# A change to a kernel

A Trainium2 kernel in Tile for eight cores. Each change is traced through the code before it is run; then its result is given, and at the end why.

## The inputs

From the reference program:

~~~python
kernel_name = 'mk_macaron_d2_jaxref_r8_4f1001'
~~~

The reference program's inputs, by name, type and shape, before any split over the cores:

~~~text
L0_attn_hidden_states: bfloat16 [4, 1024, 256]
L0_attn_Wq: bfloat16 [2048, 256]
L0_attn_bq: bfloat16 [2048]
L0_attn_Wk: bfloat16 [512, 256]
L0_attn_bk: bfloat16 [512]
L0_attn_Wv: bfloat16 [512, 256]
L0_attn_bv: bfloat16 [512]
L0_attn_Wo: bfloat16 [256, 2048]
L0_ffn_weight: bfloat16 [256, 256]
L0_ffn_bias: bfloat16 [256]
L1_attn_w_qkv: bfloat16 [256, 6144]
L1_attn_w_out: bfloat16 [2048, 256]
L1_ffn_Wr: bfloat16 [256, 1]
L1_ffn_br: bfloat16 [1]
L1_ffn_W1: bfloat16 [256, 1024]
L1_ffn_b1: bfloat16 [1024]
L1_ffn_W2: bfloat16 [1024, 256]
L1_ffn_b2: bfloat16 [256]
~~~

## The kernel

This version passes the check below.

~~~python
from concourse import mybir, bass
from concourse.kernels.custom_comms.operand import DstId, get_peer_info, remote_transfer
from concourse.libnrt import PhysicalAddress
from concourse.masks import make_identity
from concourse.replica_groups import logical_to_physical_core_id
F32 = mybir.dt.float32
BF = mybir.dt.bfloat16
HF = mybir.dt.float16
AF = mybir.ActivationFunctionType
OP = mybir.AluOpType
AX = mybir.AxisListType
MAGIC = 12582912.0
POOL = mybir.EngineType.Pool
SC = 1.0 / 128.0**0.5
LO_SUM, HI_SUM = 1e-25, 1e30
def input_shard_spec():
    return {
        "L0_attn_hidden_states": (("core_a", "core_b"), "hbm", None),
        "L1_attn_w_out": ("hbm", None),
    }
def kernel(tc, ins, outs):
    nc = tc.nc
    ins = {k: v.ap() for k, v in ins.items()}
    V, S, G, PE = nc.vector, nc.scalar, nc.gpsimd, nc.tensor
    with (
        tc.sbuf_pool(name="wp", bufs=1) as wp,
        tc.sbuf_pool(name="rot", bufs=2) as rot,
        tc.psum_pool(name="pm", bufs=4) as psM,
    ):
        bpc = tc.sbuf_pool(name="bp", bufs=1)
        bp = bpc.__enter__()
        pqc = tc.psum_pool(name="pq", bufs=4)
        psQ = pqc.__enter__()
        def mid(dt=F32):
            return psM.tile([128, 512 if dt == F32 else 1024], dt, name="mid")
        x_in = ins["L0_attn_hidden_states"].flatten().rearrange("(p j f) -> p j f", p=128, j=4)
        xin = wp.tile([128, 4, 256], BF, name="xin")
        nc.sync.dma_start(out=xin[:, 0:2], in_=x_in[:, 0:2])
        nc.scalar.dma_start(out=xin[:, 2:4], in_=x_in[:, 2:4])
        wfn = bp.tile([128, 2, 256], BF, name="wfn")
        nc.gpsimd.dma_start(out=wfn[:], in_=ins["L0_ffn_weight"].rearrange("(k p) d -> p k d", p=128))
        bfr = wp.tile([1, 256], BF, name="bfr")
        nc.scalar.dma_start(out=bfr[:], in_=ins["L0_ffn_bias"].unsqueeze(0))
        def load(pool, name, shape, src, tag=None):
            t = pool.tile(shape, BF, name=name, tag=tag or name)
            nc.sync.dma_start(out=t[:], in_=src)
            return t
        wkn = load(bp, "wkn", [128, 4, 256], ins["L0_attn_Wk"].rearrange("(k p) d -> p k d", p=128))
        wvn = load(bp, "wvn", [128, 4, 256], ins["L0_attn_Wv"].rearrange("(k p) d -> p k d", p=128))
        bkr = load(bp, "bkr", [128, 512], ins["L0_attn_bk"].unsqueeze(0).to_broadcast([128, 512]))
        bvr = load(bp, "bvr", [128, 512], ins["L0_attn_bv"].unsqueeze(0).to_broadcast([128, 512]))
        smalls = load(wp, "smalls", [16, 128], ins["L0_attn_bq"].rearrange("(k p) -> k p", p=128))
        wqn = load(bp, "wqn", [128, 16, 256], ins["L0_attn_Wq"].rearrange("(k p) d -> p k d", p=128), tag="t8b")
        won = load(bp, "won", [128, 2, 2048], ins["L0_attn_Wo"].rearrange("(k p) d -> p k d", p=128), tag="t8")
        smallb1 = load(wp, "smallb1", [8, 128], ins["L1_ffn_b1"].rearrange("(k p) -> k p", p=128))
        smallwr = load(wp, "smallwr", [2, 128], ins["L1_ffn_Wr"].rearrange("(k p) o -> k (p o)", p=128))
        brr = load(wp, "brr", [1, 1], ins["L1_ffn_br"].unsqueeze(0))
        b2r = load(wp, "b2r", [1, 256], ins["L1_ffn_b2"].unsqueeze(0))
        w1 = load(wp, "w1", [128, 2, 1024], ins["L1_ffn_W1"].rearrange("(k p) d -> p k d", p=128))
        w2 = load(wp, "w2", [128, 8, 256], ins["L1_ffn_W2"].rearrange("(k p) d -> p k d", p=128))
        wqkv = wp.tile([128, 2, 3, 1024], BF, name="wqkv")
        half = nc.sync.partition_id() % 2
        for k in range(2):
            for c in range(3):
                nc.sync.dma_start(
                    out=wqkv[:, k, c, :],
                    in_=ins["L1_attn_w_qkv"][k * 128 : (k + 1) * 128, bass.ds(half * 1024 + c * 2048, 1024)],
                )
        wout = load(wp, "wout", [128, 8, 256], ins["L1_attn_w_out"].rearrange("(k p) d -> p k d", p=128))
        idb = wp.tile([128, 128], BF, name="idb")
        make_identity(nc, idb[:])
        nhalf = wp.tile([128, 8], F32, name="nhalf")
        G.memset(nhalf[:], -0.5)
        idh = wp.tile([128, 128], HF, name="idh")
        G.tensor_copy(idh[:], idb[:])
        onesf = wp.tile([128, 128], F32, name="onesf")
        G.memset(onesf[:], 1.0)
        onesb = wp.tile([128, 128], BF, name="onesb")
        G.memset(onesb[:], 1.0)
        ones128 = wp.tile([128, 128], BF, name="ones128")
        G.memset(ones128[:], 1.0 / 128.0)
        warmr = wp.tile([128, 512], BF, name="warmr")
        G.memset(warmr[:], 0.5)
        phalf = wp.tile([128, 1], F32, name="phalf")
        G.memset(phalf[:], 0.5)
        econst = wp.tile([128, 4], F32, name="econst")
        G.memset(econst[:], 2.718281828459045)
        magic = wp.tile([128, 1], F32, name="magic")
        G.memset(magic[:], MAGIC)
        kvrecv = wp.tile([128, 516], F32, name="kvrecv")
        lcD = wp.tile([128, 2, 8], F32, name="lcD")
        lcF = wp.tile([128, 2, 8], F32, name="lcF")
        esD = wp.tile([128, 2], F32, name="esD")
        esF = wp.tile([128, 2], F32, name="esF")
        yTall = wp.tile([128, 2, 2, 512], HF, name="yTall")
        precv = wp.tile([128, 4, 256], F32, name="precv")
        ev = wp.tile([128, 4, 8, 256], BF, name="ev")
        def ln_stats(x, pre=None, post=None):
            st = rot.tile([128, 4, 6], F32, name="st")
            mv = rot.tile([128, 4, 2], F32, name="mv")
            ve = rot.tile([128, 4], F32, name="ve")
            rstd = rot.tile([128, 4], F32, name="rstd")
            def finish(j0):
                V.tensor_scalar(ve[:, j0 : j0 + 2].unsqueeze(2), mv[:, j0 : j0 + 2, 1:2], 1e-5, None, op0=OP.add)
                G.tensor_tensor(rstd[:, j0 : j0 + 2], ve[:, j0 : j0 + 2], nhalf[:, 0:2], op=OP.pow)
            with tc.manual_schedule(engines={mybir.EngineType.DVE}):
                if pre:
                    pre(0)
                    pre(1)
                V.bn_stats(st[:, 0, :], x[:, 0, :])
                V.bn_stats(st[:, 1, :], x[:, 1, :])
                if pre:
                    pre(2)
                else:
                    V.bn_stats(st[:, 2, :], x[:, 2, :])
                V.bn_aggr(mv[:, 0, :], st[:, 0, :])
                V.bn_aggr(mv[:, 1, :], st[:, 1, :])
                if pre:
                    pre(3)
                    finish(0)
                    V.bn_stats(st[:, 2, :], x[:, 2, :])
                else:
                    finish(0)
                V.bn_stats(st[:, 3, :], x[:, 3, :])
                V.bn_aggr(mv[:, 2, :], st[:, 2, :])
                V.bn_aggr(mv[:, 3, :], st[:, 3, :])
                finish(2)
                if post:
                    post(mv, rstd)
            return mv, rstd
        def warm(bank, n, after=None):
            w = bank()
            lhs = onesb[:, 0:1]
            if after is not None:
                lhs = rot.tile([128, 1], BF, name="tok", bufs=4)[:]
                V.tensor_copy(lhs, after)
            for _ in range(n):
                PE.matmul(w[0:1, 0:512], lhs, warmr[:], start=True, stop=True)
        def ln_T(x, yT, bank=None, n=0, pre=None, tile=None):
            y = rot.tile([128, 4, 256], HF, name="y")
            def post(mv, rstd):
                for j in range(4):
                    V.tensor_scalar(y[:, j, :], x[:, j, :], mv[:, j, 0:1], rstd[:, j : j + 1], op0=OP.subtract, op1=OP.mult)
            mv, rstd = ln_stats(x, pre, post)
            if n:
                warm(bank, n, x[:, 2, 0:1])
            for j in range(4):
                tp = tile() if tile else mid(HF)
                for k in range(2):
                    PE.transpose(tp[:, k * 128 : k * 128 + 128], y[:, j, k * 128 : k * 128 + 128], idh[:])
                S.copy(yT[:, :, j * 128 : j * 128 + 128], tp[:, 0:256].rearrange("p (k t) -> p k t", k=2))
                if n and j % 2:
                    warm(bank, 1 if j == 1 else 2)
            return mv, rstd
        def ffnq_front(x, hook=None, bank=None, wpost=None):
            nmean = rot.tile([128, 4], F32, name="nmean")
            def post(mv, rstd):
                V.tensor_scalar(nmean[:].unsqueeze(2), mv[:, :, 0:1], -1.0, None, op0=OP.mult)
                if wpost:
                    wpost()
            mv, rstd = ln_stats(x, post=post)
            if bank:
                warm(bank, 5, mv[:, 3, 0:1])
            xb = rot.tile([128, 4, 256], F32, name="xb", bufs=1)
            xc = rot.tile([128, 4, 256], F32, name="xc", bufs=1)
            am = rot.tile([128, 4], F32, name="am")
            xs = rot.tile([128, 4], F32, name="xs")
            qs = rot.tile([128, 4], F32, name="qs")
            xq = rot.tile([128, 4, 256], BF, name="xq", bufs=1)
            xqT = rot.tile([128, 4, 256], BF, name="xqT", bufs=1)
            for j0 in (0, 2):
                sl = slice(j0, j0 + 2)
                for j in (j0, j0 + 1):
                    S.activation(xc[:, j, :], x[:, j, :], AF.Identity, bias=nmean[:, j : j + 1])
            if hook:
                hook()
            for j0 in (0, 2):
                sl = slice(j0, j0 + 2)
                V.tensor_reduce(am[:, sl], xc[:, sl, :], axis=AX.X, op=OP.max, apply_absolute_value=True)
                V.tensor_tensor(am[:, sl], am[:, sl], rstd[:, sl], op=OP.mult)
                V.tensor_scalar(xs[:, sl], am[:, sl], 1.0 / 127.0, 1e-12, op0=OP.mult, op1=OP.max)
                V.reciprocal(qs[:, sl], xs[:, sl])
                V.tensor_tensor(qs[:, sl], qs[:, sl], rstd[:, sl], op=OP.mult)
                if bank:
                    warm(bank, 4 if j0 == 0 else 1, qs[:, j0 : j0 + 1])
                for j in (j0, j0 + 1):
                    S.activation(xc[:, j, :], xc[:, j, :], AF.Identity, scale=qs[:, j : j + 1], bias=magic[:])
                    V.tensor_scalar(xq[:, j, :], xc[:, j, :], MAGIC, 127.0, op0=OP.subtract, op1=OP.min)
                G.tensor_tensor(xb[:, sl], x[:, sl], bfb[:].unsqueeze(1).to_broadcast([128, 2, 256]), op=OP.add)
            for j in range(4):
                tp = mid(BF)
                for k in range(2):
                    PE.transpose(tp[:, k * 128 : k * 128 + 128], xq[:, j, k * 128 : k * 128 + 128], idb[:])
                S.copy(xqT[:, j, :], tp[:, 0:256])
            return xqT, xs, xb
        def ffnq_back(xqT, xs, xb):
            xn = rot.tile([128, 4, 256], F32, name="xn", bufs=3)
            for j in range(4):
                ap = mid()
                for i, (k, hl) in enumerate(((0, 0), (1, 0), (0, 1), (1, 1))):
                    PE.matmul(ap[:, 0:256], xqT[:, j, k * 128 : k * 128 + 128], wqT2[:, hl, k, :], start=i == 0, stop=i == 3)
                V.scalar_tensor_tensor(xn[:, j, :], ap[:, 0:256], xs[:, j : j + 1], xb[:, j, :], op0=OP.mult, op1=OP.add)
            return xn
        pe_order = tc.manual_schedule(engines={mybir.EngineType.PE, mybir.EngineType.Activation, POOL})
        pe_order.__enter__()
        bfb = wp.tile([128, 256], F32, name="bfb")
        def bias_half():
            tp = mid()
            PE.matmul(tp[:, 0:256], onesb[0:1, :], bfr[:], start=True, stop=True)
            S.activation(bfb[:], tp[:, 0:256], AF.Copy, scale=0.5)
        wkvT = bp.tile([128, 2, 1024], BF, name="wkvT")
        wqT = bp.tile([128, 2, 2048], BF, name="wqT")
        bq = wp.tile([128, 16], F32, name="bq")
        bq1 = wp.tile([128, 16], F32, name="bq1")
        def tr_kv(kd):
            tp = mid(BF)
            for i in range(8):
                src = wkn if i < 4 else wvn
                PE.transpose(tp[:, i * 128 : i * 128 + 128], src[:, i % 4, kd * 128 : kd * 128 + 128], idb[:])
            S.copy(wkvT[:, kd, :], tp[:])
        def tr_q(q, kd):
            tp = mid(BF)
            for i in range(8):
                PE.transpose(tp[:, i * 128 : i * 128 + 128], wqn[:, q * 8 + i, kd * 128 : kd * 128 + 128], idb[:])
            S.copy(wqT[:, kd, q * 1024 : q * 1024 + 1024], tp[:])
        wam = wp.tile([128, 2], F32, name="wam")
        wsc = wp.tile([128, 2], F32, name="wsc")
        winv = wp.tile([128, 2], F32, name="winv")
        wscH = wp.tile([128, 2], F32, name="wscH")
        wqf = bp.tile([128, 2, 256], F32, name="wqf")
        wqi = bp.tile([128, 2, 256], BF, name="wqi")
        whl = bp.tile([128, 2, 2, 256], BF, name="whl")
        wqT2 = wp.tile([128, 2, 2, 256], BF, name="wqT2")
        def quant_w():
            V.tensor_scalar(wsc[:], wam[:], 1e-8, 1.0 / 127.0, op0=OP.max, op1=OP.mult)
            V.reciprocal(winv[:], wsc[:])
            V.tensor_scalar(wscH[:], wsc[:], 0.5, None, op0=OP.mult)
            bias_half()
            for k in range(2):
                S.activation(wqf[:, k, :], wfn[:, k, :], AF.Identity, scale=winv[:, k : k + 1], bias=magic[:])
        frontA = ffnq_front(
            xin, quant_w, wpost=lambda: V.tensor_reduce(wam[:], wfn[:], axis=AX.X, op=OP.max, apply_absolute_value=True)
        )
        for k in range(2):
            V.tensor_scalar(wqi[:, k, :], wqf[:, k, :], MAGIC, 127.0, op0=OP.subtract, op1=OP.min)
            V.tensor_scalar(whl[:, 0, k, :], wqi[:, k, :], wscH[:, k : k + 1], None, op0=OP.mult)
            V.scalar_tensor_tensor(whl[:, 1, k, :], wqi[:, k, :], wscH[:, k : k + 1], whl[:, 0, k, :], op0=OP.mult, op1=OP.subtract)
        tp = mid(BF)
        for hl in range(2):
            for ko in range(2):
                for kd in range(2):
                    o = hl * 512 + kd * 256 + ko * 128
                    PE.transpose(tp[:, o : o + 128], whl[:, hl, ko, kd * 128 : kd * 128 + 128], idb[:])
        V.tensor_copy(wqT2[:].rearrange("p a b c -> p (a b c)"), tp[:])
        tr_kv(0)
        x = ffnq_back(*frontA)
        tr_kv(1)
        tr_q(0, 0)
        tr_q(0, 1)
        tr_q(1, 0)
        tr_q(1, 1)
        tp = mid(BF)
        PE.transpose(tp[:, 0:16], smalls[:], idb[0:16, 0:16])
        V.tensor_copy(bq[:], tp[:, 0:16])
        V.tensor_scalar(bq1[:], tp[:, 0:16], 1.0, None, op0=OP.add)
        woT = bp.tile([128, 16, 256], BF, name="woT", tag="t8b")
        def tr_o(q, evac):
            tp = mid(BF)
            for i in range(4):
                for ko in range(2):
                    h = q * 4 + i
                    PE.transpose(tp[:, i * 256 + ko * 128 : i * 256 + ko * 128 + 128], won[:, ko, h * 128 : h * 128 + 128], idb[:])
            evac(woT[:, q * 4 : q * 4 + 4, :].rearrange("p a b -> p (a b)"), tp[:])
        tr_o(0, S.copy)
        G.memset(ev[:].bitcast(F32), 0.0)
        rhl = bp.tile([128, 4, 128], BF, name="rhl")
        G.memset(rhl[:], 0.0)
        sel = bp.tile([128, 16, 128], BF, name="sel")
        sel0 = wp.tile([128, 16], BF, name="sel0")
        G.tensor_tensor(sel0[:], idb[:, 0:16], idb[:, 16:32], op=OP.add)
        G.tensor_copy(sel[:], sel0[:].unsqueeze(2).to_broadcast([128, 16, 128]))
        pe_order.__exit__(None, None, None)
        def prep_late():
            brb = wp.tile([128, 1], F32, name="brb")
            tp = mid()
            PE.matmul(tp[:, 0:1], onesb[0:1, :], brr[:], start=True, stop=True)
            S.copy(brb[:], tp[:, 0:1])
            b1 = wp.tile([128, 8], F32, name="b1")
            wrr = wp.tile([128, 2, 128], BF, name="wrr")
            tp = mid(BF)
            PE.transpose(tp[:, 16:24], smallb1[:], idb[0:8, 0:8])
            PE.transpose(tp[:, 24:26], smallwr[:], idb[0:2, 0:2])
            S.copy(b1[:], tp[:, 16:24])
            S.copy(wrr[:], tp[:, 24:26].unsqueeze(2).to_broadcast([128, 2, 128]))
            return brb, b1, wrr
        def prep_shift():
            ssq = wp.tile([128, 2, 2], F32, name="ssq")
            for c in range(2):
                for k in range(2):
                    junk = rot.tile([128, 1024], BF, name="e2")
                    S.activation(junk[:], wqkv[:, k, c, :], AF.Square, bias=zero1[:], accum_out=ssq[:, k, c : c + 1])
            tp = mid()
            for k in range(2):
                PE.matmul(tp[:, 0:2], onesf[:], ssq[:, k, :], start=k == 0, stop=k == 1)
            sst = wp.tile([128, 2], F32, name="sst")
            S.copy(sst[:], tp[:, 0:2])
            negc = wp.tile([128, 1], F32, name="negc")
            G.tensor_tensor(negc[:], sst[:, 0:1], sst[:, 1:2], op=OP.mult)
            G.tensor_tensor(negc[:], negc[:], phalf[:], op=OP.pow)
            G.tensor_scalar(negc[:], negc[:], -3.2 / 1024.0, 0.0, op0=OP.mult, op1=OP.add)
            return negc
        groups = [list(range(8))]
        with tc.collective(
            replica_groups=groups,
            shared_outs=[kvrecv[:], lcD[:], lcF[:], esD[:], esF[:], yTall[:], precv[:], ev[:]],
            sems=11,
        ) as cc:
            def p2p(k, dst, src):
                for arm in tc.SwitchCoreId([POOL], n=128):
                    r = arm.logical % 8
                    peer = PhysicalAddress.from_phys(logical_to_physical_core_id(arm.logical - r + (r ^ 1)))
                    info = get_peer_info(arm.pa, peer)
                    cc.remote_dma_fused(
                        [
                            remote_transfer(
                                dst_ids=[DstId(rid=peer.rid, pnc=peer.pnc)],
                                dma_engine_mask=info.peer_dma_mask,
                                remote_sem=cc.sems[k].sem,
                                src=src,
                                dst=dst,
                            )
                        ]
                    )
                cc.wait_inc(cc.sems[k], 16, acquire=[dst])
            pe_order = tc.manual_schedule(engines={mybir.EngineType.PE})
            pe_order.__enter__()
            yB = bp.tile([128, 2, 512], HF, name="yB")
            ln_T(x, yB)
            sk = bp.tile([128, 4, 512], BF, name="sk")
            vB = bp.tile([128, 4, 512], BF, name="vB")
            sq = bp.tile([128, 16, 512], BF, name="sq")
            def kv_proj(j):
                kp = mid()
                vp = mid()
                for o, pp in ((0, kp), (512, vp)):
                    for k in range(2):
                        PE.matmul(pp[:], yB[:, k, j * 128 : j * 128 + 128], wkvT[:, k, o : o + 512], start=k == 0, stop=k == 1 and o > 0)
                    if o == 0:
                        PE.matmul(pp[:], ones128[:], bkr[:], start=False, stop=True)
                e = rot.tile([128, 512], BF, name="e", bufs=4)
                S.activation(e[:], kp[:], AF.Exp)
                V.tensor_tensor(vB[:, j, :], vp[:], bvr[:], op=OP.add)
                V.tensor_scalar(e[:], e[:], 1.0, None, op0=OP.min)
                V.scalar_tensor_tensor(sk[:, j, :], kp[:], 0.0, e[:], op0=OP.max, op1=OP.add)
            def q_head(h):
                qp = psQ.tile([128, 512], F32, name="qp")
                for k in range(2):
                    PE.matmul(qp[:], wqT[:, k, h * 128 : h * 128 + 128], yB[:, k, :], start=k == 0, stop=k == 1)
                e = rot.tile([128, 512], BF, name="e", bufs=4)
                S.activation(e[:], qp[:], AF.Exp, bias=bq[:, h : h + 1])
                V.tensor_scalar(e[:], e[:], 1.0, None, op0=OP.min)
                V.scalar_tensor_tensor(sq[:, h, :], qp[:], bq1[:, h : h + 1], e[:], op0=OP.add, op1=OP.max)
            def q_pair(p):
                q_head(2 * p)
                q_head(2 * p + 1)
            def norm_half(c, fill):
                nT = mid()
                for j in range(4):
                    for i in range(8):
                        h = c * 8 + i
                        PE.matmul(nT[:, j * 8 + i : j * 8 + i + 1], sq[:, h, j * 128 : j * 128 + 128], ksc[:, h // 4 : h // 4 + 1], start=True, stop=True)
                nr = rot.tile([128, 4, 8], F32, name="nr")
                V.tensor_scalar(nr[:].rearrange("p a b -> p (a b)"), nT[:, 0:32], 1e-6, None, op0=OP.add)
                V.reciprocal(nr[:], nr[:])
                V.tensor_copy(rhl[:, :, c * 8 : c * 8 + 8], nr[:])
                V.tensor_tensor(rhl[:, :, 16 + c * 8 : 24 + c * 8], nr[:], rhl[:, :, c * 8 : c * 8 + 8], op=OP.subtract)
                fill()
                tp = mid(BF)
                for j in range(4):
                    PE.transpose(tp[:, j * 128 : j * 128 + 128], rhl[:, j, :], idb[:])
                rT = bp.tile([128, 512], BF, name="rT", bufs=2)
                V.tensor_copy(rT[:], tp[:, 0:512])
                return rT
            def m_pair(p):
                mp = mid()
                for hh in range(2):
                    h = 2 * p + hh
                    PE.matmul(mp[:, hh * 256 : hh * 256 + 256], kvT[:, h // 4, :], woT[:, h, :], start=True, stop=True)
                S.copy(M[:, 2 * p : 2 * p + 2, :].rearrange("p a b -> p (a b)"), mp[:])
            def scale_pair(p, rT):
                for h in (2 * p, 2 * p + 1):
                    rb = psQ.tile([128, 512], F32, name="qp")
                    PE.matmul(rb[:], sel[:, h, :], rT[:], start=True, stop=True)
                    V.tensor_tensor(sq[:, h, :], sq[:, h, :], rb[:], op=OP.mult)
            def out_pair(p):
                for i in range(2):
                    for j in range(4):
                        h = 2 * p + i
                        PE.matmul(
                            acc[j // 2][:, (j % 2) * 256 : (j % 2) * 256 + 256], sq[:, h, j * 128 : j * 128 + 128], M[:, h, :],
                            start=h == 0 and j % 2 == 0, stop=h == 15 and j % 2 == 1,
                        )
            for j in range(4):
                if j < 3:
                    tr_o(j + 1, S.copy)
                kv_proj(j)
            q_pair(0)
            q_pair(1)
            ksp = mid()
            for g in range(4):
                for j in range(4):
                    PE.matmul(ksp[:, g : g + 1], sk[:, j, g * 128 : g * 128 + 128], onesb[:, 0:1], start=j == 0, stop=j == 3)
            kvp = mid()
            for g in range(4):
                for j in range(4):
                    PE.matmul(
                        kvp[:, g * 128 : g * 128 + 128],
                        vB[:, j, g * 128 : g * 128 + 128],
                        sk[:, j, g * 128 : g * 128 + 128],
                        start=j == 0,
                        stop=j == 3,
                    )
            kvs = bp.tile([128, 516], F32, name="kvs")
            S.copy(kvs[:, 512:516], ksp[:, 0:4])
            S.copy(kvs[:, 0:512], kvp[:])
            p2p(0, kvrecv[:], kvs[:])
            q_pair(2)
            q_pair(3)
            kvT = bp.tile([128, 4, 128], BF, name="kvT")
            ksc = bp.tile([128, 4], BF, name="ksc")
            V.tensor_tensor(ksc[:], kvs[:, 512:516], kvrecv[:, 512:516], op=OP.add)
            V.tensor_tensor(kvT[:].rearrange("p a b -> p (a b)"), kvs[:, 0:512], kvrecv[:, 0:512], op=OP.add)
            M = bp.tile([128, 16, 256], BF, name="M", tag="t8")
            q_pair(4)
            rT = norm_half(0, lambda: (q_pair(5), [m_pair(p) for p in range(4)]))
            acc = [mid() for _ in range(2)]
            scale_pair(0, rT)
            q_pair(6)
            scale_pair(1, rT)
            q_pair(7)
            out_pair(0)
            scale_pair(2, rT)
            rT1 = norm_half(1, lambda: (scale_pair(3, rT), out_pair(1), [m_pair(p) for p in range(4, 8)], out_pair(2)))
            zero1 = wp.tile([128, 1], F32, name="zero1")
            V.tensor_scalar(zero1[:], rT1[:, 0:1], 0.0, None, op0=OP.mult)
            for p in range(4, 8):
                scale_pair(p, rT1)
                out_pair(p - 1)
            out_pair(7)
            brb, b1, wrr = prep_late()
            xB = rot.tile([128, 4, 256], F32, name="xn", bufs=3)
            for j in range(4):
                V.tensor_tensor(xB[:, j, :], x[:, j, :], acc[j // 2][:, (j % 2) * 256 : (j % 2) * 256 + 256], op=OP.add)
            x = xB
            def qbank():
                return psQ.tile([128, 512], F32, name="qp")
            warm(qbank, 6)
            x = ffnq_back(*ffnq_front(x, bank=qbank))
            pe_order.__exit__(None, None, None)
            negc = prep_shift()
            def moe(x, lcx, es, sem0, last, pool, pre=None):
                def bank():
                    return pool.tile([128, 512], F32, name="qp")
                gj = rot.tile([128, 1], F32, name="gj")
                S.activation(gj[:], (psend if last else x)[:, 0, 0:1], AF.Gelu)
                order = tc.manual_schedule(engines={mybir.EngineType.PE})
                order.__enter__()
                yT = rot.tile([128, 2, 512], HF, name="yT")
                acc = [mid() for _ in range(4)]
                for j in range(4):
                    PE.matmul(acc[j][:, 0:256], onesb[0:1, :], b2r[:], start=True, stop=False)
                mv, rstd = ln_T(x, yT, bank, 6, pre, lambda: pool.tile([128, 1024], HF, name="qp"))
                lp = bank()
                for k in range(2):
                    PE.matmul(lp[:], wrr[:, k, :], yT[:, k, :], start=k == 0, stop=k == 1)
                lcp = bank()
                for j in range(4):
                    for k in range(2):
                        PE.matmul(lcp[:, j : j + 1], yT[:, k, j * 128 : j * 128 + 128], wrr[:, k, 0:1], start=k == 0, stop=k == 1)
                lall = rot.tile([128, 512], F32, name="lall", bufs=1)
                S.activation(lall[:], lp[:], AF.Identity, bias=brb[:])
                lc = lcx[:, 0, 0:4]
                V.tensor_scalar(lc, lcp[:, 0:4], brb[:], None, op0=OP.add)
                V.reduce_max(lcx[:, 0, 4:5], lall[:], axis=AX.X)
                p2p(sem0, lcx[:, 1, 0:5], lcx[:, 0, 0:5])
                hT = rot.tile([128, 8, 512], BF, name="hT", bufs=1)
                def up(f):
                    hp = bank()
                    for k in range(2):
                        PE.matmul(hp[:], w1[:, k, f * 128 : f * 128 + 128], yT[:, k, :], start=k == 0, stop=k == 1)
                    S.activation(hT[:, f, :], hp[:], AF.Gelu, bias=b1[:, f : f + 1])
                def down(f):
                    for j in range(4):
                        PE.matmul(acc[j][:, 0:256], hT[:, f, j * 128 : j * 128 + 128], w2[:, f, :], start=False, stop=f == 7)
                def count(hf):
                    for i in range(4):
                        cm = rot.tile([128, 512], BF, name="cm", bufs=8)
                        V.tensor_scalar(cm[:], lall[:], lcx[:, hf, i : i + 1], None, op0=OP.is_lt)
                        for j in range(4):
                            PE.matmul(
                                cnt[:, j : j + 1], cm[:, j * 128 : j * 128 + 128], onesb[:, 0:1],
                                start=hf == 0 and i == 0 and j == 0, stop=hf == 1 and i == 3 and j == 3,
                            )
                up(0)
                up(1)
                up(2)
                down(0)
                up(3)
                cnt = bank()
                count(0)
                nmx = rot.tile([128, 1], F32, name="nmx")
                V.tensor_tensor(nmx[:], lcx[:, 0, 4:5], lcx[:, 1, 4:5], op=OP.max)
                e4 = rot.tile([128, 4], F32, name="e4")
                V.tensor_scalar(e4[:], lc, nmx[:], None, op0=OP.subtract)
                G.tensor_tensor(e4[:], econst[:], e4[:], op=OP.pow)
                down(1)
                up(4)
                down(2)
                count(1)
                up(5)
                down(3)
                up(6)
                down(4)
                em = rot.tile([128, 4], F32, name="em")
                V.scalar_tensor_tensor(em[:], cnt[:, 0:4], 127.5, e4[:], op0=OP.is_lt, op1=OP.mult)
                es1 = rot.tile([128, 1], F32, name="es1")
                V.reduce_sum(es1[:], em[:], axis=AX.X)
                dp = bank()
                PE.matmul(dp[:, 0:1], onesf[:], es1[:], start=True, stop=True)
                V.tensor_copy(es[:, 0:1], dp[:, 0:1])
                p2p(sem0 + 1, es[:, 1:2], es[:, 0:1])
                up(7)
                down(5)
                down(6)
                down(7)
                order.__exit__(None, None, None)
                ca = rot.tile([128, 4], F32, name="ca")
                cb = rot.tile([128, 4], F32, name="cb")
                V.tensor_scalar(ca[:], rstd[:], 0.5, None, op0=OP.mult)
                V.scalar_tensor_tensor(cb[:].unsqueeze(2), mv[:, :, 0:1], -1.0, ca[:].unsqueeze(2), op0=OP.mult, op1=OP.mult)
                V.tensor_scalar(ca[:], ca[:], 1.0, None, op0=OP.add)
                base = rot.tile([128, 4, 256], F32, name="base", bufs=1)
                for j in range(4):
                    V.tensor_scalar(base[:, j, :], x[:, j, :], ca[:, j : j + 1], cb[:, j : j + 1], op0=OP.mult, op1=OP.add)
                rd = rot.tile([128, 1], F32, name="rd")
                V.tensor_tensor(rd[:], es[:, 0:1], es[:, 1:2], op=OP.add)
                V.reciprocal(rd[:], rd[:])
                wt = rot.tile([128, 4], F32, name="wt")
                V.tensor_scalar(wt[:], em[:], rd[:], 0.5, op0=OP.mult, op1=OP.mult)
                if last:
                    xo = rot.tile([128, 4, 256], BF, name="xo", bufs=1)
                else:
                    xo = rot.tile([128, 4, 256], F32, name="xn", bufs=3)
                for j in range(4):
                    V.scalar_tensor_tensor(xo[:, j, :], acc[j][:, 0:256], wt[:, j : j + 1], base[:, j, :], op0=OP.mult, op1=OP.add)
                    if last:
                        for arm in tc.SwitchCoreId([POOL], n=128):
                            r = arm.logical % 8
                            root = PhysicalAddress.from_phys(logical_to_physical_core_id(arm.logical - r))
                            info = get_peer_info(arm.pa, root)
                            n = bin(info.peer_dma_mask).count("1")
                            cc.remote_dma_fused(
                                [
                                    remote_transfer(
                                        dst_ids=[DstId(rid=root.rid, pnc=root.pnc)],
                                        dma_engine_mask=info.peer_dma_mask,
                                        remote_sem=cc.sems[sem0 + 2 + j].sem,
                                        src=xo[:, j, :],
                                        dst=ev[:, j, r, :],
                                    )
                                ]
                            )
                            if r == 0:
                                tot = 0
                                for q in range(8):
                                    pq = PhysicalAddress.from_phys(logical_to_physical_core_id(arm.logical + q))
                                    tot += bin(get_peer_info(pq, root).peer_dma_mask).count("1")
                                cc.wait_inc(cc.sems[sem0 + 2 + j], tot, acquire=[ev[:, j]])
                        nc.sync.dma_start(
                            out=outs[0].ap().flatten().rearrange("(r p j f) -> j p r f", r=8, p=128, j=4)[j], in_=ev[:, j]
                        )
                return xo
            x = moe(x, lcD, esD, 1, False, psQ)
            bpc.__exit__(None, None, None)
            epc = tc.sbuf_pool(name="ep", bufs=1, reuse_waits="tile")
            ep = epc.__enter__()
            pqc.__exit__(None, None, None)
            psc = tc.psum_pool(name="ps", bufs=2)
            psS = psc.__enter__()
            def big():
                return psS.tile([128, 1024], F32, name="big")
            e_order = tc.manual_schedule(engines={mybir.EngineType.PE})
            e_order.__enter__()
            ln_T(x, yTall[:, 0], lambda: big()[:, 0:512], 7)
            p2p(3, yTall[:, 1], yTall[:, 0])
            vE = ep.tile([128, 8, 8, 129], BF, name="vE")
            V.memset(vE[:, :, :, 128:129].rearrange("p a b c -> p (a b) c"), 1.0)
            OT = ep.tile([128, 8, 1024], BF, name="OT")
            sums = ep.tile([128, 8, 8], F32, name="sums")
            psend = ep.tile([128, 4, 256], F32, name="psend")
            xE = rot.tile([128, 4, 256], F32, name="xn", bufs=3)
            def qk_tiles():
                qT = ep.tile([128, 1024], HF, name="qT", bufs=2)
                kT = ep.tile([128, 1024], HF, name="kT", bufs=2)
                return qT, kT
            def qk_piece(h, qk, c, hf):
                pp = mid()
                for k in range(2):
                    PE.matmul(pp[:], wqkv[:, k, c, h * 128 : h * 128 + 128], yTall[:, hf, k, :], start=k == 0, stop=k == 1)
                V.tensor_copy(qk[c][:, hf * 512 : hf * 512 + 512], pp[:])
            def v_piece(q, kt):
                pp = mid()
                for k in range(2):
                    PE.matmul(
                        pp[:], yTall[:, kt // 4, k, (kt % 4) * 128 : (kt % 4) * 128 + 128],
                        wqkv[:, k, 2, q * 512 : q * 512 + 512], start=k == 0, stop=k == 1,
                    )
                V.tensor_copy(vE[:, kt, q * 4 : q * 4 + 4, 0:128], pp[:].rearrange("p (a b) -> p a b", a=4))
            def score(qk, P, kt):
                qT, kT = qk
                sp = big()
                for hf in range(2):
                    PE.matmul(sp[:, hf * 512 : hf * 512 + 512], kT[:, kt * 128 : kt * 128 + 128], qT[:, hf * 512 : hf * 512 + 512], start=True, stop=True)
                S.activation(P[:, kt, :], sp[:], AF.Exp, bias=negc[:], scale=SC)
            QO = (4, 5, 6, 7, 0, 1, 2, 3)
            def av(h, P, op_, i, qt):
                for kt in range(8):
                    PE.matmul(op_[:, i * 129 : i * 129 + 129], P[:, kt, qt * 128 : qt * 128 + 128], vE[:, kt, h, :], start=kt == 0, stop=kt == 7)
            def normalise(h, op_, qt):
                ov = op_[:, 0:258].rearrange("p (a b) -> p a b", b=129)
                V.tensor_copy(sums[:, h, qt : qt + 2].unsqueeze(2), ov[:, :, 128:129])
                rs = rot.tile([128, 2], F32, name="rs")
                V.reciprocal(rs[:], sums[:, h, qt : qt + 2])
                on = rot.tile([128, 2, 128], BF, name="on", bufs=3)
                V.tensor_tensor(on[:], ov[:, :, 0:128], rs[:].unsqueeze(2).to_broadcast([128, 2, 128]), op=OP.mult)
                return on
            def transp(h, on, qt):
                tp = mid(BF)
                for i in range(2):
                    PE.transpose(tp[:, i * 128 : i * 128 + 128], on[:, i, :], idb[:])
                V.tensor_copy(OT[:, h, qt * 128 : qt * 128 + 256], tp[:, 0:256])
            def outproj(h0, h1, qt):
                op_ = mid()
                for h in range(h0, h1):
                    PE.matmul(op_[:, 0:256], OT[:, h, qt * 128 : qt * 128 + 128], wout[:, h, :], start=h == h0, stop=h == h1 - 1)
                return op_
            def part_out(qt):
                op_ = outproj(0, 7, qt)
                if qt < 4:
                    V.tensor_tensor(xE[:, qt, :], x[:, qt, :], op_[:, 0:256], op=OP.add)
                else:
                    S.copy(psend[:, qt - 4, :], op_[:, 0:256])
            def last_out(qt):
                op_ = outproj(7, 8, qt)
                dst = xE[:, qt, :] if qt < 4 else psend[:, qt - 4, :]
                V.tensor_tensor(dst, dst, op_[:, 0:256], op=OP.add)
            if True:
                qk = qk_tiles()
                for c in (1, 0):
                    qk_piece(0, qk, c, 0)
                for kt in range(4):
                    v_piece(0, kt)
                for c in (0, 1):
                    qk_piece(0, qk, c, 1)
                prev = None
                pend = []
                vq = [(1, kt) for kt in range(8)]
                for h in range(9):
                    if h < 8:
                        P = ep.tile([128, 8, 1024], BF, name="P", bufs=2)
                    nqk = qk_tiles() if h < 7 else None
                    for s in range(8):
                        if h < 8:
                            score(qk, P, s)
                        if h < 7 and s < 4:
                            qk_piece(h + 1, nqk, s // 2, s % 2)
                        if h == 0 and s >= 4:
                            v_piece(0, s)
                        if 1 <= h <= 4 and s in (4, 6):
                            v_piece(*vq.pop(0))
                        if h == 8:
                            part_out(QO[s])
                        if h > 0:
                            qt = QO[s]
                            if s % 2 == 0:
                                op_ = mid()
                            av(h - 1, prev, op_, s % 2, qt)
                            if len(pend) and s % 2 == 0:
                                transp(*pend.pop(0))
                            if s % 2 == 1:
                                pend.append((h - 1, normalise(h - 1, op_, qt - 1), qt - 1))
                            if h == 8 and s in (2, 4, 6) :
                                if s > 2:
                                    last_out(QO[s - 4])
                                    last_out(QO[s - 3])
                    qk = nqk
                    prev = P
                while pend:
                    p_ = pend.pop(0)
                    transp(*p_)
                chk = rot.tile([128, 64], F32, name="chk")
                cnt1 = rot.tile([128, 1], F32, name="cnt1")
                sf = sums[:].rearrange("p a b -> p (a b)")
                V.tensor_scalar(chk[:], sf, LO_SUM, None, op0=OP.is_ge)
                V.scalar_tensor_tensor(chk[:], sf, HI_SUM, chk[:], op0=OP.is_le, op1=OP.mult)
                V.reduce_sum(cnt1[:], chk[:], axis=AX.X)
                cp = mid()
                PE.matmul(cp[:, 0:1], onesf[:], cnt1[:], start=True, stop=True)
                bad = rot.tile([128, 1], mybir.dt.int32, name="bad")
                V.tensor_scalar(bad[:], cp[:, 0:1], -1.0, 8192.0, op0=OP.mult, op1=OP.add)
            e_order.__exit__(None, None, None)
            nbad = nc.values_load(bad[0:1, 0:1], min_val=0, max_val=8192)
            with tc.If(nbad > 0, preferred_fallthrough_block=False):
                with tc.For_i(0, 8, 1) as h:
                    qkf = qk_tiles()
                    for c in range(2):
                        for hf in range(2):
                            pp = mid()
                            for k in range(2):
                                PE.matmul(pp[:], wqkv[:, k, c, bass.ds(h * 128, 128)], yTall[:, hf, k, :], start=k == 0, stop=k == 1)
                            V.tensor_copy(qkf[c][:, hf * 512 : hf * 512 + 512], pp[:])
                    for qt in range(8):
                        sp = big()
                        for hf in range(2):
                            PE.matmul(sp[:, hf * 512 : hf * 512 + 512], qkf[0][:, qt * 128 : qt * 128 + 128], qkf[1][:, hf * 512 : hf * 512 + 512], start=True, stop=True)
                        mx = rot.tile([128, 1], F32, name="mx")
                        V.reduce_max(mx[:], sp[:], axis=AX.X)
                        V.tensor_scalar(mx[:], mx[:], -SC, None, op0=OP.mult)
                        sm = rot.tile([128, 1], F32, name="sm")
                        pf = rot.tile([128, 1024], BF, name="e2")
                        S.activation(pf[:], sp[:], AF.Exp, bias=mx[:], scale=SC, accum_out=sm[:])
                        V.reciprocal(sm[:], sm[:])
                        V.tensor_scalar(pf[:], pf[:], sm[:], None, op0=OP.mult)
                        tp = mid(BF)
                        for kt in range(8):
                            PE.transpose(tp[:, kt * 128 : kt * 128 + 128], pf[:, kt * 128 : kt * 128 + 128], idb[:])
                        pt = rot.tile([128, 1024], BF, name="e2")
                        S.copy(pt[:], tp[:])
                        of = mid()
                        for kt in range(8):
                            PE.matmul(of[:, 0:128], vE[:, kt, bass.ds(h, 1), 0:128].rearrange("p a b -> p (a b)"), pt[:, kt * 128 : kt * 128 + 128], start=kt == 0, stop=kt == 7)
                        V.tensor_copy(OT[:, bass.ds(h, 1), qt * 128 : qt * 128 + 128].rearrange("p a b -> p (a b)"), of[:, 0:128])
                for qt in range(8):
                    op_ = outproj(0, 7 if qt < 4 else 8, qt)
                    if qt < 4:
                        V.tensor_tensor(xE[:, qt, :], x[:, qt, :], op_[:, 0:256], op=OP.add)
                    else:
                        V.tensor_copy(psend[:, qt - 4, :], op_[:, 0:256])
            p2p(4, precv[:], psend[:])
            for s in range(4, 8):
                last_out(QO[s])
            psc.__exit__(None, None, None)
            pfc = tc.psum_pool(name="pf", bufs=4, reuse_waits="tile")
            moe(
                xE, lcF, esF, 5, True, pfc.__enter__(),
                lambda j: V.tensor_tensor(xE[:, j, :], xE[:, j, :], precv[:, j, :], op=OP.add),
            )
            pfc.__exit__(None, None, None)
            epc.__exit__(None, None, None)
~~~

## The check

Each version is built for the chip and then run in the instruction-level simulator with its race detector on. The run must end, and the outputs must be finite and agree with the reference within bounds. A version can fail by a data race, a semaphore race, a deadlock, NaN or inf, wrong values, a read of memory that it has not written, or a refusal by the build. The simulator fills memory that was never written with NaN and refuses most reads of bytes that still belong to an earlier tile. Tile gives a tile its slot at its first write; tiles of one tag take their slots in the order in which the code first writes them, while other ready work may be reordered; a deadlock over slots is found when the kernel is built. The race detector takes semaphore waits and drains, with what follows from them, as order. Queue order serves between TensorE's matmuls and transposes, except in the row-tile case below; on another engine it does not order a compute instruction's write after an earlier compute instruction's read, whatever the distance. It also counts as data races, when nothing orders them, two engines on one PSUM bank and 32-partition quadrant, reads included; two matmuls from different row tiles of one tiling mode into one bank and quadrant; and two Pool instructions in which different Q7 cores both read or both write the same 16 partitions, the cores being counted from each operand's start partition. A wait on an engine's compute instruction covers its earlier compute instructions. Most reads of SBUF or PSUM bytes last written under another tensor's name are refused, padding included.

## Change 1, to the kernel above

~~~diff
--- before.py
+++ after.py
@@ -136,20 +136,22 @@
                 V.tensor_copy(lhs, after)
             for _ in range(n):
                 PE.matmul(w[0:1, 0:512], lhs, warmr[:], start=True, stop=True)
-        def ln_T(x, yT, bank=None, n=0, pre=None, tile=None):
+        def ln_T(x, yT, bank=None, n=0, pre=None, tile=None, early=0):
             y = rot.tile([128, 4, 256], HF, name="y")
             def post(mv, rstd):
                 for j in range(4):
                     V.tensor_scalar(y[:, j, :], x[:, j, :], mv[:, j, 0:1], rstd[:, j : j + 1], op0=OP.subtract, op1=OP.mult)
+            if early:
+                warm(bank, early)
             mv, rstd = ln_stats(x, pre, post)
-            if n:
+            if n and not early:
                 warm(bank, n, x[:, 2, 0:1])
             for j in range(4):
                 tp = tile() if tile else mid(HF)
                 for k in range(2):
                     PE.transpose(tp[:, k * 128 : k * 128 + 128], y[:, j, k * 128 : k * 128 + 128], idh[:])
                 S.copy(yT[:, :, j * 128 : j * 128 + 128], tp[:, 0:256].rearrange("p (k t) -> p k t", k=2))
-                if n and j % 2:
+                if n and j % 2 and not early:
                     warm(bank, 1 if j == 1 else 2)
             return mv, rstd
         def ffnq_front(x, hook=None, bank=None, wpost=None):
@@ -469,7 +471,7 @@
                 acc = [mid() for _ in range(4)]
                 for j in range(4):
                     PE.matmul(acc[j][:, 0:256], onesb[0:1, :], b2r[:], start=True, stop=False)
-                mv, rstd = ln_T(x, yT, bank, 6, pre, lambda: pool.tile([128, 1024], HF, name="qp"))
+                mv, rstd = ln_T(x, yT, bank, 6, pre, lambda: pool.tile([128, 1024], HF, name="qp"), 5 if last else 0)
                 lp = bank()
                 for k in range(2):
                     PE.matmul(lp[:], wrr[:, k, :], yT[:, k, :], start=k == 0, stop=k == 1)
@@ -708,6 +710,8 @@
                 PE.matmul(cp[:, 0:1], onesf[:], cnt1[:], start=True, stop=True)
                 bad = rot.tile([128, 1], mybir.dt.int32, name="bad")
                 V.tensor_scalar(bad[:], cp[:, 0:1], -1.0, 8192.0, op0=OP.mult, op1=OP.add)
+                for s in range(4, 8):
+                    last_out(QO[s])
             e_order.__exit__(None, None, None)
             nbad = nc.values_load(bad[0:1, 0:1], min_val=0, max_val=8192)
             with tc.If(nbad > 0, preferred_fallthrough_block=False):
@@ -741,14 +745,12 @@
                             PE.matmul(of[:, 0:128], vE[:, kt, bass.ds(h, 1), 0:128].rearrange("p a b -> p (a b)"), pt[:, kt * 128 : kt * 128 + 128], start=kt == 0, stop=kt == 7)
                         V.tensor_copy(OT[:, bass.ds(h, 1), qt * 128 : qt * 128 + 128].rearrange("p a b -> p (a b)"), of[:, 0:128])
                 for qt in range(8):
-                    op_ = outproj(0, 7 if qt < 4 else 8, qt)
+                    op_ = outproj(0, 8, qt)
                     if qt < 4:
                         V.tensor_tensor(xE[:, qt, :], x[:, qt, :], op_[:, 0:256], op=OP.add)
                     else:
                         V.tensor_copy(psend[:, qt - 4, :], op_[:, 0:256])
             p2p(4, precv[:], psend[:])
-            for s in range(4, 8):
-                last_out(QO[s])
             psc.__exit__(None, None, None)
             pfc = tc.psum_pool(name="pf", bufs=4, reuse_waits="tile")
             moe(
~~~

### Trace

1. The hunks in order.
 - `ln_T` gains `early=0`. With `early` set, it issues `warm(bank, early)` before `ln_stats`, and skips both the token-gated `warm(bank, n, x[:, 2, 0:1])` and the warms between transposes. Touched: tag `qp` of the bank pool, rot tag `tok`, PE order.
 - `moe` passes a seventh argument, `5 if last else 0`. Only the last MoE, on pool `pf`, changes.
 - Four `last_out(QO[s])` calls, s = 4..7, are added before `e_order.__exit__`. Touched: `mid` (psM), OT, wout, xE[:, 0..3].
 - The fallback uses `outproj(0, 8, qt)` for all qt.
 - The four `last_out` calls after `p2p(4, ...)` are removed.

2. Arguments. The signature is `(x, yT, bank, n, pre, tile, early)`, and the call gives `x, yT, bank, 6, pre, lambda, 5 if last else 0`, so position seven is `early`. The first MoE has `last=False`, so early is 0 and `n and not early` equals `n`. The call `ln_T(x, yTall[:, 0], lambda: big()[:, 0:512], 7)` and the `yB` call keep the default 0. Only the last MoE differs.

3. The early warm itself. `warm(bank, 5)` has `after=None`, so lhs is `onesb[:, 0:1]`, a [128,1] BF operand, and the moving operand is `warmr[:]`, [128,512] BF. Both were written by Pool memsets in wp, which stays open. The output `w[0:1, 0:512]` is 512 fp32, or 2048 bytes, exactly one bank. Each matmul has start and stop, so the value is 128 · 0.5 = 64, finite. Nobody reads it. The operands are legal, and the form equals `warm(qbank, 6)` in the middle part.

4. Is the bank of that first `pf` tile free of its former reader? The old first write to `pf` was gated by a token that V copied from `x[:, 2, 0:1]`; the new one has no such gate. The `pf` pool reuses the four banks of `psS`: two `big` tiles of [128,1024] F32, 4 KiB or two banks each.
 On the ordinary path, the last readers of `big` are the Exp activations of h = 7, `S.activation(P[:, kt, :], sp[:], ...)`. At h = 8, `av(7, prev, ...)` runs for kt = 0..7 over every P block, so PE has already waited for all eight activations.
 On the fallback path, sp is read by `V.reduce_max` and then by `S.activation(pf[:], sp[:], ...)`. PE then transposes pf after V scaled it, and that V instruction follows both reads: by its own order on V, and by its dependency on ACT. With PE in program order, the early warm follows both readers even apart from the waits that `reuse_waits="tile"` supplies. No bank collision arises.

5. Slots of `qp` in the last MoE, with 4 bufs. Old first writes: w, tp0, tp1, w, tp2, tp3, w, lp, lcp, and so on. New: w, tp0, tp1, tp2, tp3, lp, lcp, hp0, hp1, hp2, hp3, cnt, ... The fifth tile, tp3, needs the slot of w, which is released once its last matmul is done; lp needs the slot of tp0, released by its `S.copy`. These copies depend only on transposes already issued.
 From `count(0)` until `em`, cnt holds one slot while up(4), up(5) and up(6) rotate through the other three, each freed by its Gelu. dp follows after `em` has read cnt, and up(7) follows dp. No cycle appears. `acc` holds all four `mid` slots through the MoE as before, and the transposes use `tile()`, not `mid`, so psM is not asked for a fifth.

6. Does anything need the removed warms? They read `tok` and wrote a bank that nobody reads. The transposes depend on y through V's writes to `y[:, j, :]`, and y on `mv`, `rstd` and `pre`. `pre(j)` adds precv after the acquire in `p2p(4)`. All these are data dependencies tracked by Tile, so the token carried no needed order.
 The early matmuls sit ahead of `ln_stats` in PE order only; DVE's own manual order there contains no warm copy, since `after` is None. So no PE-to-V cycle forms.

7. The moved `last_out`. `QO[4..7]` is 0,1,2,3. Inside the h = 8 loop, s = 4 calls `last_out(4)` and `last_out(5)`, and s = 6 calls `last_out(6)` and `last_out(7)`. That completes psend. The moved calls complete xE rows 0..3.
 Is OT for head 7 at columns 0..511 written first? Pairs are appended at s = 1,3,5,7 with qt-1 = 4,6,0,2, and the pops lag. At h = 8, s = 0 pops the leftover of h = 7, s = 2 pops qt 4, s = 4 pops qt 6, s = 6 pops qt 0. The last, qt 2, is flushed by `while pend`. The moved code stands after that flush, so all four blocks are written.
 For s = 4 the loop's `last_out(4)` runs after the pop of qt 4 at s = 2, and is unchanged.
 The xE rows were first written by `part_out(QO[s])` at h = 8, s = 4..7, again earlier. `last_out(0)` adds OT head 7 through `outproj(7, 8, 0)`, with start and stop both true on its single matmul.

8. psM slots at the moved place. `cp` takes a slot and is read by V for `bad`. The four last_out tiles then follow, each freed by one V add. The fourth of them needs a slot again, that of `cp`. `bad` depends on cp alone, and no V add waits on a later PE instruction. No stall closes into a cycle. On NaN: chk reads `sums`, untouched by the move, and bad reads cp.

9. The fallback's arithmetic. It rewrites OT for all heads 0..7 and all qt. Old: xE rows got heads 0..6, then head 7 was added by the trailing last_out. New: the trailing call is gone, and `outproj(0, 8, qt)` sums heads 0..7 in one accumulation, start at h = 0 and stop at h = 7. `V.tensor_tensor(xE[:, qt, :], x[:, qt, :], ...)` overwrites from x, so the earlier head-7 addition is discarded, not counted twice. With the branch not taken, xE holds x + heads 0..6 + head 7. Both paths are right.

10. Does the moved code conflict with writes inside the If? PE reads OT in last_out, then V writes OT in the loop: a write after read across engines, between tiles that Tile tracks, and the If is a scheduling unit. The xE add and the xE overwrite are both on V, also tracked. `x`, the MoE result under tag `xn`, is read in the If as before; xE is the third live `xn` request at most, and no new `xn` tile is made.

11. Semaphores and remote traffic. `p2p(4, precv[:], psend[:])` stays after the If and psend is final there on either path. The removed block held no wait or increment of its own. Its consumers of xE, `pre(j)`, still follow the V adds through tracked reads. Indices 0..10 of the 11 sems are unchanged.

12. Weighing. No added SBUF, no new name without a writer, no lost data wait. The riskiest new access is the ungated PE write of `w` into banks formerly `big`; it is closed by `av(7, ...)` reading every P block, and in the fallback by the transposes that wait on V's scaling of pf. The remaining doubt is builder behaviour around the If and pool reuse. The forecast is a pass.

Verdict before the run: it passes the check (chance of passing: 90 in 100).

### Result

The version passed the check.

## Why change 1 passed

A near version deadlocked:

~~~text
concourse.bass_interp.DeadlockException: Deadlock detected!
Tile big_3342 (needed by I-3312, BassTileLoopBlock from kernel.py::719) is waiting for a slot of tag 'big' (without tag= or offset=, a tile's tag is its name) of pool 'ps' (bufs=2); only 1 of that tag's slots is held (by big_3291), but this control-flow block can't start until as many are free as its body uses.
If the tiles on a line above must be live at the same time, raise bufs= for their tag or give some of them another tag.
Core 0 deadlocked waiting for tile slot big_3342 (space=PSUM, bytes=524288, tag=Some("big_ps_1699")) in instruction I-3312
[cut]
~~~

From that version to this one (the hunks that bear on the fault; 3 others are left out):

~~~diff
--- before.py
+++ after.py
@@ -709,9 +711,6 @@
                 bad = rot.tile([128, 1], mybir.dt.int32, name="bad")
                 V.tensor_scalar(bad[:], cp[:, 0:1], -1.0, 8192.0, op0=OP.mult, op1=OP.add)
-                own = big()
-                def own_last():
-                    for qt in range(4):
-                        PE.matmul(own[:, qt * 256 : qt * 256 + 256], OT[:, 7, qt * 128 : qt * 128 + 128], wout[:, 7, :], start=True, stop=True)
-                own_last()
+                for s in range(4, 8):
+                    last_out(QO[s])
             e_order.__exit__(None, None, None)
             nbad = nc.values_load(bad[0:1, 0:1], min_val=0, max_val=8192)
@@ -747,13 +746,10 @@
                         V.tensor_copy(OT[:, bass.ds(h, 1), qt * 128 : qt * 128 + 128].rearrange("p a b -> p (a b)"), of[:, 0:128])
                 for qt in range(8):
-                    op_ = outproj(0, 7 if qt < 4 else 8, qt)
+                    op_ = outproj(0, 8, qt)
                     if qt < 4:
                         V.tensor_tensor(xE[:, qt, :], x[:, qt, :], op_[:, 0:256], op=OP.add)
                     else:
                         V.tensor_copy(psend[:, qt - 4, :], op_[:, 0:256])
-                own_last()
             p2p(4, precv[:], psend[:])
-            for qt in range(4):
-                V.tensor_tensor(xE[:, qt, :], xE[:, qt, :], own[:, qt * 256 : qt * 256 + 256], op=OP.add)
             psc.__exit__(None, None, None)
             pfc = tc.psum_pool(name="pf", bufs=4, reuse_waits="tile")
~~~

The easiest place to break was the entry to the fallback. The near version made `own = big()`, filled it with `own_last()` before the branch, filled it again inside the If, and read it in the V adds after `p2p(4, precv[:], psend[:])`. So one of the two `big` slots stayed held across the whole If.

The message states the rule: a control-flow block "can't start until as many are free as its body uses". Its body asks for `sp = big()` in the qt loop; tag `big` has bufs=2, and one slot was held by big_3291, which must be `own`, the only `big` tile still read after the block. Its release lay behind the block, so the build found a deadlock and no program existed.

In this version `last_out` takes its tile from `outproj`, that is from `mid()`. `V.tensor_tensor(dst, dst, op_[:, 0:256], op=OP.add)` consumes each tile at once, before `values_load`. The result waits in SBUF, in `xE`, so no PSUM tile from the moved code spans the If.

The fallback stays right without a trailing head-7 add: `outproj(0, 8, qt)` sums all eight heads and the add from `x` overwrites `xE`. That arithmetic follows from the code; whether the run took the branch is not printed.

The ungated `warm(bank, early)` is covered too: `av` at h = 8 reads all of P, whose Exp writers were the last ordinary readers of `big`.

On a chip. No chip run of this version is shown, and a pass in the simulator leaves that open.

The trace in hindsight. The forecast was right. One clause is false: step 6 says that the removed warms read `tok`, but the `warm(bank, 1 if j == 1 else 2)` calls have `after=None` and read `onesb`; nothing turns on it. Steps 7 to 9 decided it: OT is flushed before the moved calls, each `mid` tile is freed by a V add, and the overwrite from `x` prevents counting head 7 twice.

The gap is in steps 8 and 10. Slots were counted along the straight code, but the condition for starting the block was never asked; "the If is a scheduling unit" came close. Step 12 ranked the early warm as riskiest and left "builder behaviour around the If and pool reuse" as an open doubt. The result settles that doubt for this version: the build found no slot cycle. Whether the fallback's own values were checked stays open, since no output shows the branch taken.

To carry over. When work is moved ahead of a Tile If or loop, list every pool tile still to be read after the block and check that its tag keeps as many free slots as the body uses beyond those that its own tiles already hold; finishing the sum into SBUF before the block avoids holding one.
